# A change to a kernel

A Trainium2 kernel in raw Bass. Each change is traced through the code before it is run; then its result is given, and at the end why.

## The inputs

From the reference program:

~~~python
kernel_name = 'mk_gnn_preln_d2_gnn_r32_af7b15'
~~~

The reference program's inputs, by name, type and shape:

~~~text
x: float32 [3125, 256]
src: int32 [53125]
dst: int32 [53125]
edge_type_2: int32 [53125]
edge_weight: float32 [53125]
L0_gnn_w1: float32 [256, 256]
L0_gnn_gamma1: float32 [256]
L0_gnn_beta1: float32 [256]
L0_gnn_w2: float32 [256, 256]
L0_gnn_eps_weight: float32 [1]
L0_gnn_gamma_h: float32 [256]
L0_gnn_beta_h: float32 [256]
L1_gnn_W_rel: float32 [2, 256, 256]
L1_gnn_b_rel: float32 [2, 256]
L1_gnn_W_ih: float32 [1024, 256]
L1_gnn_b_ih: float32 [1024]
L1_gnn_b_hh: float32 [1024]
L1_gnn_W1: float32 [128, 256]
L1_gnn_b1: float32 [128]
L1_gnn_W2: float32 [128, 128]
L1_gnn_b2: float32 [128]
L1_gnn_W3: float32 [256, 128]
L1_gnn_b3: float32 [256]
~~~

## The kernel

This version passes the check below. Parts that the changes do not touch are left out, as marked.

~~~python
from contextlib import ExitStack
import numpy as np
import concourse.bass as bass
from concourse import mybir
F32 = mybir.dt.float32
BF16 = mybir.dt.bfloat16
I32 = mybir.dt.int32
ALU = mybir.AluOpType
ACT = mybir.ActivationFunctionType
AX_X = mybir.AxisListType.X
ds = bass.ds
P = 128
N = 3125
D = 256
E = 53125
CH = 13
G = 32
GP = G + 2
EG = CH * P
NPAD = G * EG - E
T = 25
TB = 5
NB = T // TB
BN = TB * P
NP = T * P
RUNS = G // 2
BLK = 196
LAST = N - (RUNS - 1) * BLK
HB = BLK // 2
LASTH = LAST - HB
WW = 408
WN = 8
AGW = WW * WN
EPS = 1e-5
assert NPAD >= 0 and RUNS * BLK >= N and AGW >= N + P and T * P >= N
assert GP * CH >= G * CH
COLS = {}
# ... lines 38 to 45 left out
NCOLS = _at
class Steps:
    def __init__(self, eng, sem):
        self.eng, self.sem, self.base, self.n = eng, sem, 0, 0
    def mark(self, ins):
        ins.then_inc(self.sem, 1)
        self.n += 1
    def sync(self):
        self.eng.wait_ge(self.sem, self.base + self.n)
    def enter(self, turn, per):
        self.before = self.base + self.n
        self.per = per
        self.base, self.n = turn * per + self.before, 0
    def leave(self, turns):
        assert self.n == self.per, (self.n, self.per)
        self.base, self.n = self.before + turns * self.per, 0
def wait_alone(eng, sem, value):
    eng.wait_ge(sem, value)
    eng.nop(nofuse=True)
def build(nc, x, edges, weights, firsts, params, out):
    tab = nc.dram_tensor("ln_table", (NP, D), F32, kind="Internal").ap()
    mtab = nc.dram_tensor("message_table", (2 * NP, D), F32, kind="Internal").ap()
    x1d = nc.dram_tensor("layer0_out", (NP, D), F32, kind="Internal").ap()
    with ExitStack() as ctx:
        def sb(name, shape, dt=F32):
            return ctx.enter_context(nc.sbuf_tensor(name, shape, dt))
        def sem(name):
            return ctx.enter_context(nc.semaphore(name))
        ps = ctx.enter_context(nc.psum_tensor("ps", [P, 8, 512], F32))
# ... lines 75 to 77 left out
        h0t = sb("h0t", [P, 2, NP])
        nodes = sb("nodes", [P, 2, AGW])
        deg = sb("deg", [P, AGW])
        msg = sb("msg", [P, 2 * CH, D])
        oh = sb("oh", [P, 2 * CH, P])
        ohb = sb("ohb", [P, 2 * CH, P], BF16)
        ed = sb("ed", [P, GP, 3, CH], I32)
        ew = sb("ew", [P, GP, CH])
        st = sb("st", [P, 2, 3, CH], I32)
        stw = sb("stw", [P, 2, CH])
        bi = sb("bi", [P, GP], I32)
        ones = sb("ones", [P, P], BF16)
        onef = sb("onef", [P, 1])
        yb = sb("yb", [P, 2, BLK])
        lst = sb("lst", [P, TB, 6])
        lm = sb("lm", [P, 2, 6, TB])
        zst = sb("zst", [P, 2, RUNS, 6])
        yst = sb("yst", [P, 2, RUNS, 6])
        bnv = sb("bnv", [P, 2, 2, 2])
        bns = sb("bns", [P, 2, 4, 2])
        bg = sb("bg", [P, 6])
        tmp = sb("tmp", [P, G * CH])
        tmp2 = sb("tmp2", [P, G * CH])
        cnt = sb("cnt", [P, 4])
        badi = sb("badi", [1, 1], I32)
        epsc = sb("epsc", [P, 1])
        flat = h0t[:, :, :].rearrange("p h n -> p (h n)")
        r_sb = flat[:, 0:2 * BN].rearrange("p (h n) -> p h n", h=2)
        h1 = flat[:, 2 * BN:4 * BN].rearrange("p (t d) -> p t d", t=TB)
        h1t = sb("h1t", [P, 2, BN])
        hid = h0[:, 0:10, :].rearrange("p t d -> p (t d)").rearrange("p (r h n) -> p r h n", r=2, h=2)
        mst = h0[:, 10:20, :].rearrange("p (t r) d -> p t r d", r=2)
        at = 0
        def view(n, parts=P):
            nonlocal at
            at += n
            return flat[0:parts, at - n:at]
        gat = view(6 * BLK).rearrange("p (k n) -> p k n", k=6)
        cc = view(6 * BLK).rearrange("p (k h n) -> p k h n", k=3, h=2)
# ... lines 117 to 120 left out
        def col(name):
            return par[:, COLS[name][0]:COLS[name][1]]
# ... lines 123 to 135 left out
        s_var, s_std, s_rstd, s_h0, s_tab = (sem(n) for n in ("s_var", "s_std", "s_rstd", "s_h0", "s_tab"))
        s_tr, s_h0t = sem("s_tr"), sem("s_h0t")
        s_st = [sem(f"s_st{h}") for h in range(2)]
        s_oh = [sem(f"s_oh{h}") for h in range(2)]
        s_slot = [sem(f"s_slot{k}") for k in range(2 * CH)]
        s_sum = [sem(f"s_sum{h}") for h in range(2)]
        s_add = [sem(f"s_add{h}") for h in range(2)]
        s_cnt, s_cntp, s_flag = sem("s_cnt"), sem("s_cntp"), sem("s_flag")
        zs = {n: sem("z_" + n) for n in ("yb", "mm", "cp", "st", "degm", "degs")}
        s_bn = [sem(f"s_bn{k}") for k in range(2)]
        s_bnv = [sem(f"s_bnv{k}") for k in range(2)]
        s_bnd = [sem(f"s_bnd{k}") for k in range(2)]
        s_hr = sem("s_hr")
        s_w2 = [sem(f"s_w2{k}") for k in range(2)]
        s_y = [sem(f"s_y{k}") for k in range(2)]
        s_r, s_ta, s_x1, s_var1, s_std1, s_rstd1, s_h1, s_tb, s_h1t = (
            sem(n) for n in ("s_r", "s_ta", "s_x1", "s_var1", "s_std1", "s_rstd1", "s_h1", "s_tb", "s_h1t"))
        s_l1, s_hid, s_l2, s_l2a, s_m, s_mtab, s_x1d, s_zero = (
            sem(n) for n in ("s_l1", "s_hid", "s_l2", "s_l2a", "s_m", "s_mtab", "s_x1d", "s_zero"))
        ms = {n: sem("m_" + n) for n in (
            "gmm", "gact", "c", "tc", "hn", "w1", "a1", "w2", "a2", "w3", "out", "xb", "st0", "st1")}
        block = ctx.enter_context(nc.Block())
        @block.sync
        def _(sp):
            for b in range(NB):
                sp.dma_start(xh[:, b * TB:(b + 1) * TB, :],
                             x[b * BN:(b + 1) * BN, :].rearrange("(t p) d -> p t d", p=P)).then_inc(s_x[b], 16)
            for b in range(NB):
                sp.wait_ge(s_h0, b + 1)
                sp.dma_start(tab[b * BN:(b + 1) * BN, :].rearrange("(t p) d -> p t d", p=P),
                             h0[:, b * TB:(b + 1) * TB, :]).then_inc(s_tab, 16)
            with sp.Fori(0, NB) as b:
                sp.wait_ge(s_x1, b + 1)
                sp.dma_start(x1d[ds(b * BN, BN), :].rearrange("(t p) d -> p t d", p=P),
                             xh[:, ds(b * TB, TB), :]).then_inc(s_x1d, 16)
                sp.wait_ge(s_m, (b + 1) * TB)
                for r in range(2):
                    sp.dma_start(mtab[ds(b * BN + r * NP, BN), :].rearrange("(t p) d -> p t d", p=P),
                                 mst[:, :, r, :]).then_inc(s_mtab, 16)
            def load_rows(n):
                sp.wait_ge(ms["out"], n)
                sp.dma_start(xb[:, :, :], x1d[ds(n * BLK, BLK), :].rearrange("(a p) d -> p a d", p=HB)
                             ).then_inc(ms["xb"], 16)
            sp.wait_ge(s_x1d, 16 * NB)
            with sp.Fori(0, RUNS - 1) as n:
                load_rows(n)
                sp.wait_ge(ms["out"], n + 1)
                sp.dma_start(out[ds(n * BLK, BLK), :].rearrange("(a p) d -> p a d", p=HB),
                             ost[:, :, :]).then_inc(ms["st0"], 16)
            load_rows(RUNS - 1)
            sp.wait_ge(ms["out"], RUNS)
            at = (RUNS - 1) * BLK
            sp.dma_start(out[at:at + HB, :], ost[:, 0, :]).then_inc(ms["st1"], 16)
            sp.dma_start(out[at + HB:N, :], ost[0:LASTH, 1, :]).then_inc(ms["st1"], 16)
            sp.wait_ge(ms["st0"], 16 * (RUNS - 1))
            sp.wait_ge(ms["st1"], 32)
        @block.gpsimd
        def _(pool):
            pool.memset(ones[:, :], 1.0)
            pool.memset(onef[:, :], 1.0)
            pool.memset(epsc[:, :], EPS)
            pool.memset(nodes[:, :, :], 0.0)
            pool.memset(deg[:, :], 0.0).then_inc(s_const, 1)
            def gathers(h, turn, table, row, written):
                pool.wait_ge(*written)
                wait_alone(pool, s_st[h], turn + 1)
                for c in range(CH):
                    pool.indirect_dma_start(
                        msg[:, h * CH + c, :], None, table,
                        bass.IndirectOffsetOnAxis(ap=st[:, h, row, c:c + 1], axis=0)
                    ).then_inc(s_slot[h * CH + c], 16)
            with pool.Fori(0, RUNS) as i:
                for h in range(2):
                    gathers(h, i, tab, 0, (s_tab, 16 * NB))
            with pool.Fori(0, RUNS) as i:
                for h in range(2):
                    gathers(h, i + RUNS + (1 - h), mtab, 1, (s_mtab, 32 * NB))
        @block.tensor
        def _(pe):
            pe.wait_ge(s_par, 16)
            for t in range(T):
                if t % TB == 0:
                    pe.wait_ge(s_h0, t // TB + 1)
                if t >= 2:
                    pe.wait_ge(s_h0t, t - 1)
                for h in range(2):
                    last = pe.transpose(ps[:, 3 + t % 2, h * P:(h + 1) * P], h0[:, t, h * P:(h + 1) * P], ident)
                last.then_inc(s_tr, 1)
            pe.wait_ge(s_const, 1)
            def products(h, turn, layer, chunks):
                if chunks[0] == 0:
                    pe.wait_ge(s_oh[h], turn + (1 - h) * layer + 1)
                    pe.wait_ge(s_add[h], turn)
                for c in chunks:
                    k = h * CH + c
                    pe.wait_ge(s_slot[k], turn * 16 + 16)
                    pe.matmul(ps[:, h, 0:P], msg[:, k, 0:P], oh[:, k, :], start=(c == 0), stop=(c == CH - 1),
                              skip_group_check=True)
                    last = pe.matmul(ps[:, h, P:2 * P], msg[:, k, P:2 * P], oh[:, k, :], start=False,
                                     stop=(c == CH - 1), skip_group_check=True)
                    if layer == 0:
                        last = pe.matmul(ps[:, h, 2 * P:3 * P], ones[:, :], ohb[:, k, :], start=False,
                                         stop=(c == CH - 1), skip_group_check=True)
                if chunks[-1] == CH - 1:
                    last.then_inc(s_sum[h], 1)
            def z_mm(n, w):
                pe.wait_ge(zs["yb"], n + 1)
                pe.wait_ge(zs["cp"], n)
                for o in range(2):
                    for i in range(2):
                        last = pe.matmul(ps[:, 2, o * BLK:o * BLK + w], w1[:, i, o * P:(o + 1) * P], yb[:, i, 0:w],
                                         start=(i == 0), stop=(i == 1), skip_group_check=True)
                last.then_inc(zs["mm"], 1)
            early, late = list(range(6)), list(range(6, CH))
            def edge_loop(layer, dense):
                o = layer * RUNS
                full = early + late
                products(0, o, layer, full)
                products(1, o, layer, full)
                products(0, 1 + o, layer, full)
                with pe.Fori(1, RUNS - 1) as i:
                    dense(i - 1, BLK, lambda part: products(1, i + o, layer, part), i + o + 1, 0)
                    products(0, i + o + 1, layer, full)
                dense(RUNS - 2, BLK, lambda part: products(1, RUNS - 1 + o, layer, part), RUNS + o, 0)
                dense(RUNS - 1, LAST, None, RUNS + o, RUNS + o)
            def dense0(n, w, more, added_a, added_b):
                if more:
                    more(early)
                z_mm(n, w)
                if more:
                    more(late)
            def count_outside():
                pe.wait_ge(s_cnt, 1)
                pe.matmul(ps[0:1, 5, 0:1], cnt[:, 2:3], onef[:, :], start=True, stop=True).then_inc(s_cntp, 1)
            count_outside()
            edge_loop(0, dense0)
            def w2_mm(n, turn, k, w):
                pe.wait_ge(s_hr, n + 1)
                pe.wait_ge(s_y[k], turn)
                for o in range(2):
                    for i in range(2):
                        last = pe.matmul(ps[:, 6 + k, o * BLK:o * BLK + w], w2[:, i, o * P:(o + 1) * P],
                                         nodes[:, i, ds(n * BLK, w)], start=(i == 0), stop=(i == 1),
                                         skip_group_check=True)
                last.then_inc(s_w2[k], 1)
            with pe.Fori(0, RUNS // 2 - 1) as j:
                for k in range(2):
                    w2_mm(j * 2 + k, j, k, BLK)
            w2_mm(RUNS - 2, RUNS // 2 - 1, 0, BLK)
            w2_mm(RUNS - 1, RUNS // 2 - 1, 1, LAST)
            def to_nodes(b):
                pe.wait_ge(s_r, b + 1)
                pe.wait_ge(s_h1t, b)
                for t in range(TB):
                    for h in range(2):
                        last = pe.transpose(ps[:, 3 + t // 2, (t % 2) * D + h * P:(t % 2) * D + (h + 1) * P],
                                            r_sb[:, h, t * P:(t + 1) * P], ident)
                last.then_inc(s_ta, 1)
            def to_features(b):
                pe.wait_ge(s_h1, b + 1)
                pe.wait_ge(s_x1, b + 1)
                for t in range(TB):
                    for h in range(2):
                        last = pe.transpose(ps[:, 3 + t // 2, (t % 2) * D + h * P:(t % 2) * D + (h + 1) * P],
                                            h1[:, t, h * P:(h + 1) * P], ident)
                last.then_inc(s_tb, 1)
# ... lines 302 to 314 left out
            def second_mm(b, tiles):
                pe.wait_ge(s_hid, b * 8 + 8)
                for t in tiles:
                    pe.wait_ge(s_l2a, b * TB + (t - 1 if t >= 2 else 0))
                    for r in range(2):
                        for i in range(2):
                            last = pe.matmul(ps[:, t % 2, r * D:(r + 1) * D], hid[:, r, i, t * P:(t + 1) * P],
                                             wrel[:, r, i, :], start=(i == 0), stop=(i == 1), skip_group_check=True)
                    last.then_inc(s_l2, 1)
            to_nodes(0)
            to_features(0)
            with pe.Fori(0, NB - 1) as b:
                to_nodes(b + 1)
                first_mm(b)
                second_mm(b, [0, 1])
                to_features(b + 1)
                second_mm(b, [2, 3, 4])
            first_mm(NB - 1)
            second_mm(NB - 1, list(range(TB)))
            def dense1(n, w, more, added_a, added_b):
                if more:
                    more([0])
                pe.wait_ge(s_add[0], added_a)
                if added_b:
                    pe.wait_ge(s_add[1], added_b)
                pe.wait_ge(ms["gact"], n)
                for k in range(6):
                    for i in range(2):
                        last = pe.matmul(ps[:, 3 + k // 2, (k % 2) * BLK:(k % 2) * BLK + w], wih[:, i, k, :],
                                         nodes[:, i, ds(n * BLK, w)], start=(i == 0), stop=(i == 1),
                                         skip_group_check=True)
                last.then_inc(ms["gmm"], 1)
                if more:
                    more([1, 2, 3, 4, 5])
                pe.wait_ge(ms["hn"], n + 1)
                for i in range(2):
                    last = pe.matmul(ps[:, 2, 0:w], m1[:, i, :], cc[:, 2, i, 0:w], start=(i == 0), stop=(i == 1),
                                     skip_group_check=True)
                last.then_inc(ms["w1"], 1)
                if more:
                    more([6, 7, 8])
                pe.wait_ge(ms["a1"], n + 1)
                pe.matmul(ps[:, 2, BLK:BLK + w], m2, mm1[:, 0:w], start=True, stop=True,
                          skip_group_check=True).then_inc(ms["w2"], 1)
                if more:
                    more([9, 10, 11, 12])
                pe.wait_ge(ms["a2"], n + 1)
                pe.wait_ge(ms["out"], n)
                pe.matmul(ps[0:HB, 6, 0:D], mm2[:, 0:HB], m3, start=True, stop=True, skip_group_check=True)
                pe.matmul(ps[0:w - HB, 6, D:2 * D], mm2[:, HB:w], m3, start=True, stop=True,
                          skip_group_check=True).then_inc(ms["w3"], 1)
            edge_loop(1, dense1)
        @block.scalar
        def _(act):
            act.dma_start(ed[:, :, :, :], edges).then_inc(s_edge, 16)
            act.dma_start(bi[:, :], firsts).then_inc(s_edge, 16)
            act.dma_start(ew[:, :, :], weights).then_inc(s_edge, 16)
            act.dma_start(par[:, :], params).then_inc(s_par, 16)
            act.wait_ge(s_const, 1)
            def spread(b, k, var, done, count):
                act.wait_ge(var, count)
                act.activation(lm[:, k, 3, :], lm[:, k, 2, :], ACT.Sqrt, bias=epsc[:, 0:1]).then_inc(done, 1)
            def normal0(b):
                act.wait_ge(s_rstd, b + 1)
                for t in range(TB):
                    last = act.activation(h0[:, b * TB + t, :], xh[:, b * TB + t, :], ACT.Relu,
                                          bias=lm[:, b % 2, 5, t:t + 1], scale=lm[:, b % 2, 4, t:t + 1])
                last.then_inc(s_h0, 1)
            spread(0, 0, s_var, s_std, 1)
            for b in range(NB):
                if b + 1 < NB:
                    spread(b + 1, (b + 1) % 2, s_var, s_std, b + 2)
                normal0(b)
            act.wait_ge(s_par, 16)
            for t in range(T):
                act.wait_ge(s_tr, t + 1)
                act.activation(h0t[:, :, t * P:(t + 1) * P],
                               ps[:, 3 + t % 2, 0:2 * P].rearrange("p (h n) -> p h n", h=2), ACT.Copy,
                               scale=col("eps")[:, 0:1]).then_inc(s_h0t, 1)
            def z_act(n, w):
                act.wait_ge(zs["degm"], n + 1)
                act.activation(deg[:, ds(n * BLK, w)], deg[:, ds(n * BLK, w)], ACT.Sqrt).then_inc(zs["degs"], 1)
                act.wait_ge(zs["mm"], n + 1)
                act.activation(nodes[:, :, ds(n * BLK, w)],
                               ps[:, 2, 0:2 * BLK].rearrange("p (h n) -> p h n", h=2)[:, :, 0:w],
                               ACT.Copy).then_inc(zs["cp"], 1)
# ... lines 401 to 403 left out
            def bn_std(k):
                act.wait_ge(s_bnv[k], 1)
                act.activation(bns[:, k, 0, :], bnv[:, k, :, 1], ACT.Sqrt, bias=epsc[:, 0:1]).then_inc(s_bnd[k], 1)
            bn_std(0)
            act.wait_ge(s_bn[0], 1)
            def relu_z(n, w):
                for h in range(2):
                    last = act.activation(nodes[:, h, ds(n * BLK, w)], nodes[:, h, ds(n * BLK, w)], ACT.Relu,
                                          bias=bns[:, 0, 3, h:h + 1], scale=bns[:, 0, 2, h:h + 1])
                last.then_inc(s_hr, 1)
# ... lines 414 to 418 left out
            def relu_y(b):
                act.wait_ge(s_ta, b)
                for h in range(2):
                    last = act.activation(r_sb[:, h, :], nodes[:, h, ds(b * BN, BN)], ACT.Relu,
                                          bias=bns[:, 1, 3, h:h + 1], scale=bns[:, 1, 2, h:h + 1])
                last.then_inc(s_r, 1)
            def normal1(b, tiles):
                if tiles[0] == 0:
                    act.wait_ge(s_rstd1, b + 1)
                    act.wait_ge(s_tb, b)
                for t in tiles:
                    last = act.activation(h1[:, t, :], xh[:, ds(b * TB + t, 1), :].rearrange("p a d -> p (a d)"),
                                          ACT.Relu, bias=lm[:, 0, 5, t:t + 1], scale=lm[:, 0, 4, t:t + 1])
                if tiles[-1] == TB - 1:
                    last.then_inc(s_h1, 1)
            def hidden(b, ks):
                for k in ks:
                    r, o, c = k // 4, k // 2 % 2, k % 2
                    act.wait_ge(s_l1, b * 8 + k + 1)
                    act.activation(hid[:, r, o, c * (BN // 2):(c + 1) * (BN // 2)], ps[:, 6 + k % 2, 0:BN // 2],
                                   ACT.Relu, bias=brel[:, r, o:o + 1]).then_inc(s_hid, 1)
            def message_relu(b):
                for t in range(TB):
                    act.wait_ge(s_l2a, b * TB + t + 1)
                    act.activation(mst[:, t, :, :], mst[:, t, :, :], ACT.Relu).then_inc(s_m, 1)
# ... lines 444 to 457 left out
            def mlp_act(n, w):
                act.wait_ge(ms["gmm"], n + 1)
                for k in range(6):
                    last = act.activation(gat[:, k, 0:w], ps[:, 3 + k // 2, (k % 2) * BLK:(k % 2) * BLK + w],
                                          ACT.Tanh if k in (2, 3) else ACT.Sigmoid, bias=bg[:, k:k + 1])
                last.then_inc(ms["gact"], 1)
                act.wait_ge(ms["c"], n + 1)
                act.activation(cc[:, 1, :, 0:w], cc[:, 0, :, 0:w], ACT.Tanh).then_inc(ms["tc"], 1)
                act.wait_ge(ms["w1"], n + 1)
                act.activation(mm1[:, 0:w], ps[:, 2, 0:w], ACT.Relu, bias=col("b1")).then_inc(ms["a1"], 1)
                act.wait_ge(ms["w2"], n + 1)
                act.activation(mm2[:, 0:w], ps[:, 2, BLK:BLK + w], ACT.Relu, bias=col("b2")).then_inc(ms["a2"], 1)
            with act.Fori(0, RUNS - 1) as n:
                mlp_act(n, BLK)
            mlp_act(RUNS - 1, LAST)
        @block.vector
        def _(dve):
# ... lines 475 to 481 left out
            dve.wait_ge(s_const, 1)
            def row_moments(k, var):
                me, mo, ve, vo = lst[:, :, 1], lst[:, :, 4], lst[:, :, 2], lst[:, :, 5]
                own.sync()
                dve.tensor_tensor(lm[:, k, 0, :], me, mo, ALU.add)
                dve.tensor_tensor(lm[:, k, 1, :], me, mo, ALU.subtract)
                own.mark(dve.tensor_tensor(lm[:, k, 2, :], ve, vo, ALU.add))
                own.sync()
                dve.tensor_scalar(lm[:, k, 0, :], lm[:, k, 0, :], 0.5, None, ALU.mult)
                own.mark(dve.scalar_tensor_tensor(out=lm[:, k, 1, :], in0=lm[:, k, 1, :], scalar=D / 4.0,
                                                  in1=lm[:, k, 1, :], op0=ALU.mult, op1=ALU.mult))
                own.sync()
                own.mark(dve.tensor_tensor(lm[:, k, 2, :], lm[:, k, 2, :], lm[:, k, 1, :], ALU.add))
                own.sync()
                dve.tensor_scalar(lm[:, k, 2, :], lm[:, k, 2, :], 1.0 / D, None, ALU.mult).then_inc(var, 1)
            def row_scales(k, std, count, done):
                dve.wait_ge(std, count)
                own.mark(dve.reciprocal(lm[:, k, 4, :], lm[:, k, 3, :]))
                own.sync()
                dve.scalar_tensor_tensor(out=lm[:, k, 5, :], in0=lm[:, k, 0, :], scalar=-1.0, in1=lm[:, k, 4, :],
                                         op0=ALU.mult, op1=ALU.mult).then_inc(done, 1)
            for b in range(NB):
                dve.wait_ge(s_x[b], 16)
                if b >= 2:
                    dve.wait_ge(s_h0, b - 1)
                for t in range(TB):
                    last = dve.bn_stats(lst[:, t, :], xh[:, b * TB + t, :])
                own.mark(last)
                row_moments(b % 2, s_var)
                if b >= 1:
                    row_scales((b - 1) % 2, s_std, b, s_rstd)
            row_scales((NB - 1) % 2, s_std, NB, s_rstd)
            def stage(h, turn, g, layer):
                if layer == 0:
                    dve.tensor_copy(stw[:, h, :], ew[:, ds(g, 1), :].rearrange("p a c -> p (a c)"))
                dve.tensor_copy(st[:, h, :, :], ed[:, ds(g, 1), :, :].rearrange("p a k c -> p (a k) c")
                                ).then_inc(s_st[h], 1)
                dve.wait_ge(s_st[h], turn + (1 - h) * layer + 1)
                rel = st[:, h, 2, :].bitcast(F32)
                for c in range(CH):
                    k = h * CH + c
                    if layer == 0:
                        dve.tensor_scalar(oh[:, k, :], iota[:, 0:P], rel[:, c:c + 1], stw[:, h, c:c + 1],
                                          ALU.is_equal, ALU.mult)
                        last = dve.tensor_scalar(ohb[:, k, :], iota[:, 0:P], rel[:, c:c + 1], None, ALU.is_equal)
                    else:
                        last = dve.tensor_scalar(oh[:, k, :], iota[:, 0:P], rel[:, c:c + 1], None, ALU.is_equal)
                last.then_inc(s_oh[h], 1)
            def add(h, turn, g, layer):
                dve.wait_ge(s_sum[h], turn + 1)
                base = dve.value_load(bi[0:1, ds(g, 1)], min_val=0, max_val=N - 1)
                dve.wait_ge(s_add[1 - h], turn + h)
                if layer == 0:
                    dve.tensor_tensor(deg[:, ds(base, P)], deg[:, ds(base, P)], ps[:, h, 2 * P:3 * P], ALU.add)
                win = nodes[:, :, ds(base, P)]
                dve.tensor_tensor(win, win, ps[:, h, 0:2 * P].rearrange("p (h n) -> p h n", h=2), ALU.add
                                  ).then_inc(s_add[h], 1)
            def z_in(n, w):
                dve.wait_ge(zs["mm"], n)
                if w == BLK:
                    dve.wait_ge(s_add[0], n + 2)
                else:
                    dve.wait_ge(s_add[1], RUNS)
                dve.tensor_tensor(yb[:, :, 0:w], nodes[:, :, ds(n * BLK, w)], h0t[:, :, ds(n * BLK, w)],
                                  ALU.add).then_inc(zs["yb"], 1)
                d = deg[:, ds(n * BLK, w)]
                dve.tensor_scalar(d, d, 1.0, None, ALU.max).then_inc(zs["degm"], 1)
            def z_out(n, w):
                wait_alone(dve, zs["degs"], n + 1)
                d = deg[:, ds(n * BLK, w)]
                dve.reciprocal(d, d)
                wait_alone(dve, zs["cp"], n + 1)
                for h in range(2):
                    last = dve.bn_stats(zst[:, h, ds(n, 1), :].rearrange("p a s -> p (a s)"),
                                        nodes[:, h, ds(n * BLK, w)])
                last.then_inc(zs["st"], 1)
            def edge_loop(layer, before, after, per):
                o = layer * RUNS
                stage(0, o, 0, layer)
                stage(1, o, 1, layer)
                if layer == 0:
                    outside()
                add(0, o, 0, layer)
                stage(0, 1 + o, 2, layer)
                add(1, o, 1, layer)
                stage(1, 1 + o, 3, layer)
                add(0, 1 + o, 2, layer)
                stage(0, 2 + o, 4, layer)
                with dve.Fori(1, RUNS - 1) as i:
                    own.enter(i - 1, per)
                    before(i - 1, BLK)
                    add(1, i + o, i * 2 + 1, layer)
                    stage(1, i + o + 1, i * 2 + 3, layer)
                    after(i - 1, BLK)
                    add(0, i + o + 1, i * 2 + 2, layer)
                    stage(0, i + o + 2, i * 2 + 4, layer)
                    own.leave(RUNS - 2)
                before(RUNS - 2, BLK)
                add(1, RUNS - 1 + o, G - 1, layer)
                after(RUNS - 2, BLK)
                before(RUNS - 1, LAST)
                after(RUNS - 1, LAST)
            def outside():
                rel = ed[:, 0:G, 2, :].bitcast(F32)
                t1 = tmp[:, :].rearrange("p (g c) -> p g c", g=G)
                t2 = tmp2[:, :].rearrange("p (g c) -> p g c", g=G)
                own.mark(dve.tensor_scalar(t1, rel, 0.0, None, ALU.is_lt))
                own.sync()
                own.mark(dve.scalar_tensor_tensor(out=t2, in0=rel, scalar=float(P - 1), in1=t1, op0=ALU.is_gt,
                                                  op1=ALU.add))
                own.sync()
                dve.reduce_sum(cnt[:, 0:1], tmp2[:, :], axis=AX_X)
                own.mark(dve.tensor_tensor(tmp[:, 0:G], bi[:, 0:G], col("lim"), ALU.is_lt))
                own.sync()
                own.mark(dve.reduce_sum(cnt[:, 1:2], tmp[:, 0:G], axis=AX_X))
                own.sync()
                dve.tensor_tensor(cnt[:, 2:3], cnt[:, 0:1], cnt[:, 1:2], ALU.add).then_inc(s_cnt, 1)
                dve.wait_ge(s_cntp, 1)
                dve.tensor_scalar(badi[:, :], ps[0:1, 5, 0:1], -float(NPAD), None, ALU.add).then_inc(s_flag, 1)
                for b in range(NB):
                    sl = slice(b * TB, (b + 1) * TB)
                    last = dve.tensor_tensor(xh[:, sl, :], xh[:, sl, :], h0[:, sl, :], ALU.add)
                own.mark(last)
                own.mark(dve.tensor_tensor(bg[:, :], col("bih"), col("bhh"), ALU.add))
            dve.wait_ge(s_par, 16)
            edge_loop(0, z_in, z_out, 0)
            dve.wait_ge(zs["st"], RUNS)
            def bn_scales(k, stats, gamma, beta):
                own.sync()
                for h in range(2):
                    last = dve.bn_aggr(bnv[:, k, h, :], stats[:, h, :, :].rearrange("p r s -> p (r s)"))
                last.then_inc(s_bnv[k], 1)
                dve.wait_ge(s_bnd[k], 1)
                own.mark(dve.reciprocal(bns[:, k, 1, :], bns[:, k, 0, :]))
                own.sync()
                own.mark(dve.tensor_tensor(bns[:, k, 2, :], bns[:, k, 1, :], gamma, ALU.mult))
                own.sync()
                own.mark(dve.tensor_tensor(bns[:, k, 1, :], bnv[:, k, :, 0], bns[:, k, 2, :], ALU.mult))
                own.sync()
                dve.tensor_tensor(bns[:, k, 3, :], beta, bns[:, k, 1, :], ALU.subtract).then_inc(s_bn[k], 1)
            bn_scales(0, zst, col("g1"), col("be1"))
            def y_out(n, turn, k, w):
                dve.wait_ge(s_w2[k], turn + 1)
                y = nodes[:, :, ds(n * BLK, w)]
                d = deg[:, ds(n * BLK, w)]
# ... lines 627 to 630 left out
                last.then_inc(s_y[k], 1)
                wait_alone(dve, s_y[k], turn + 1)
                for h in range(2):
                    last = dve.bn_stats(yst[:, h, ds(n, 1), :].rearrange("p a s -> p (a s)"),
# ... lines 635 to 659 left out
            def features(b):
                dve.wait_ge(s_tb, b + 1)
                for t, k, bank in banks:
                    last = dve.tensor_copy(
                        h1t[:, :, t * P:(t + k) * P].rearrange("p h (t n) -> p t h n", t=k),
                        ps[:, bank, 0:k * D].rearrange("p (t h n) -> p t h n", t=k, h=2))
                last.then_inc(s_h1t, 1)
            def message_bias(b, tiles):
                if tiles[0] == 0:
                    dve.wait_ge(s_mtab, b * 32)
                for t in tiles:
                    dve.wait_ge(s_l2, b * TB + t + 1)
                    dve.tensor_tensor(mst[:, t, :, :], ps[:, t % 2, :].rearrange("p (r d) -> p r d", r=2), brow,
                                      ALU.add).then_inc(s_l2a, 1)
            residual(0)
            features(0)
            with dve.Fori(0, NB - 1) as b:
                own.enter(b, 5)
                residual(b + 1)
                message_bias(b, [0, 1])
                features(b + 1)
                message_bias(b, [2, 3, 4])
                own.leave(NB - 1)
            dve.wait_ge(s_r, NB)
            own.mark(dve.memset(nodes[:, :, :], 0.0))
            message_bias(NB - 1, list(range(TB)))
            def mlp_in(n, w):
                dve.wait_ge(ms["gact"], n + 1)
                dve.tensor_tensor(cc[:, 0, :, 0:w], gat[:, 0:2, 0:w], gat[:, 2:4, 0:w], ALU.mult
                                  ).then_inc(ms["c"], 1)
                dve.wait_ge(ms["tc"], n + 1)
                dve.tensor_tensor(cc[:, 2, :, 0:w], gat[:, 4:6, 0:w], cc[:, 1, :, 0:w], ALU.mult
                                  ).then_inc(ms["hn"], 1)
            def mlp_out(n, w):
                dve.wait_ge(ms["w3"], n + 1)
                dve.wait_ge(ms["xb"], n * 16 + 16)
                dve.wait_ge(ms["st0"], n * 16)
                b3 = col("b3")
                for a, k in ((0, HB), (1, w - HB)):
                    last = dve.tensor_tensor(ost[0:k, a, :], ps[0:k, 6, a * D:(a + 1) * D], b3[0:k, :], ALU.add)
                own.mark(last)
                own.sync()
                for a, k in ((0, HB), (1, w - HB)):
                    last = dve.tensor_tensor(ost[0:k, a, :], ost[0:k, a, :], xb[0:k, a, :], ALU.add)
                last.then_inc(ms["out"], 1)
            edge_loop(1, mlp_in, mlp_out, 1)
def kernel(**inputs):
    import concourse.bacc as _bacc
    from concourse.bass_utils import run_bass_kernel_spmd as _run
    g = {k: np.asarray(v) for k, v in inputs.items()}
    def chunks(a, fill):
        full = np.full(GP * EG, fill, a.dtype)
        full[:E] = a
        return full.reshape(GP, CH, P).transpose(2, 0, 1)
    edges = np.stack([chunks(g["src"], 0), chunks(g["edge_type_2"], 0), chunks(g["dst"], -1)], axis=2)
    firsts = np.zeros(GP, np.int32)
    firsts[:G] = g["dst"][::EG]
    def halves(w):
        return np.ascontiguousarray(w.T).reshape(-1, P, w.shape[0]).transpose(1, 0, 2).reshape(P, -1)
    def cols(v):
        return v.reshape(-1, P).T
    used = [0, 1, 4, 5, 6, 7]
    wih = g["L1_gnn_W_ih"].reshape(8, P, D)[used].reshape(6 * P, D)
    pieces = {
        "w1": halves(g["L0_gnn_w1"]), "w2": halves(g["L0_gnn_w2"]),
        "wrel": np.concatenate([halves(g["L1_gnn_W_rel"][r]) for r in range(2)], axis=1),
        "wih": halves(wih), "m1": halves(g["L1_gnn_W1"]), "m2": halves(g["L1_gnn_W2"]), "m3": halves(g["L1_gnn_W3"]),
        "g1": cols(g["L0_gnn_gamma1"]), "be1": cols(g["L0_gnn_beta1"]),
        "gh": cols(g["L0_gnn_gamma_h"]), "beh": cols(g["L0_gnn_beta_h"]), "brel": cols(g["L1_gnn_b_rel"]),
        "bih": cols(g["L1_gnn_b_ih"])[:, used], "bhh": cols(g["L1_gnn_b_hh"])[:, used],
        "b1": cols(g["L1_gnn_b1"]), "b2": cols(g["L1_gnn_b2"]),
        "eps": np.broadcast_to(g["L0_gnn_eps_weight"][None], (P, 1)),
        "brow": np.broadcast_to(g["L1_gnn_b_rel"].reshape(1, -1), (P, 2 * D)),
        "b3": np.broadcast_to(g["L1_gnn_b3"][None], (P, D)),
        "ident": np.eye(P, dtype=np.float32),
        "iota": np.broadcast_to(np.arange(WW, dtype=np.float32), (P, WW)),
        "lim": np.broadcast_to(np.array([max(k - 1, 0) // 2 * BLK for k in range(G)], np.float32), (P, G)),
    }
    params = np.zeros((P, NCOLS), np.float32)
    for name, (a, b) in COLS.items():
        params[:, a:b] = pieces[name]
    x = np.zeros((NP, D), np.float32)
    x[:N] = g["x"]
    arrays = {
        "x": x,
        "edges": np.ascontiguousarray(edges.astype(np.int32)),
        "weights": np.ascontiguousarray(chunks(g["edge_weight"], 0)),
        "firsts": np.ascontiguousarray(np.broadcast_to(firsts, (P, GP))),
        "params": params,
    }
    nc = _bacc.Bacc("TRN2", target_bir_lowering=False, num_devices=1)
    args = [nc.dram_tensor("in_" + n, a.shape, mybir.dt.from_np(a.dtype), kind="ExternalInput").ap()
            for n, a in arrays.items()]
    out = nc.dram_tensor("out", (N, D), F32, kind="ExternalOutput").ap()
    build(nc, *args, out)
    r = _run(nc, [{"in_" + n: a for n, a in arrays.items()}], core_ids=[0])
    return r.results[0]["out"]
~~~

## The check

Each version is built for the chip and then run in the instruction-level simulator with its race detector on. The run must end, and the outputs must be finite and agree with the reference within bounds. A version can fail by a data race, a semaphore race, a deadlock, NaN or inf, wrong values, a read of memory that it has not written, or a refusal by the build. The simulator fills memory that was never written with NaN and refuses most reads of bytes that still belong to an earlier tile. The race detector takes semaphore waits and drains, with what follows from them, as order. Queue order serves between TensorE's matmuls and transposes, except in the row-tile case below; on another engine it does not order a compute instruction's write after an earlier compute instruction's read, whatever the distance. It also counts as data races, when nothing orders them, two engines on one PSUM bank and 32-partition quadrant, reads included; two matmuls from different row tiles of one tiling mode into one bank and quadrant; and two Pool instructions in which different Q7 cores both read or both write the same 16 partitions, the cores being counted from each operand's start partition. A wait on an engine's compute instruction covers its earlier compute instructions. Most reads of SBUF or PSUM bytes last written under another tensor's name are refused, padding included.

## Change 1, to the kernel above

~~~diff
--- before.py
+++ after.py
@@ -90,7 +90,7 @@
         onef = sb("onef", [P, 1])
         yb = sb("yb", [P, 2, BLK])
         lst = sb("lst", [P, TB, 6])
-        lm = sb("lm", [P, 2, 6, TB])
+        lm = sb("lm", [P, NB, 6, TB])
         zst = sb("zst", [P, 2, RUNS, 6])
         yst = sb("yst", [P, 2, RUNS, 6])
         bnv = sb("bnv", [P, 2, 2, 2])
@@ -101,6 +101,7 @@
         cnt = sb("cnt", [P, 4])
         badi = sb("badi", [1, 1], I32)
         epsc = sb("epsc", [P, 1])
+        woff = sb("woff", [P, 1])
         flat = h0t[:, :, :].rearrange("p h n -> p (h n)")
         r_sb = flat[:, 0:2 * BN].rearrange("p (h n) -> p h n", h=2)
         h1 = flat[:, 2 * BN:4 * BN].rearrange("p (t d) -> p t d", t=TB)
@@ -154,6 +155,22 @@
             sem(n) for n in ("s_l1", "s_hid", "s_l2", "s_l2a", "s_m", "s_mtab", "s_x1d", "s_zero"))
         ms = {n: sem("m_" + n) for n in (
             "gmm", "gact", "c", "tc", "hn", "w1", "a1", "w2", "a2", "w3", "out", "xb", "st0", "st1")}
+        g_slot = [sem(f"g_slot{c}") for c in range(CH)]
+        g_st, g_oh, g_sum, g_add, g_off = (
+            sem(n) for n in ("g_st", "g_oh", "g_sum", "g_add", "g_off"))
+        def branch(eng, general, ordered):
+            eng.wait_ge(s_flag, 1)
+            outside = eng.value_load(badi[0:1, 0:1], min_val=0, max_val=1 << 17)
+            with eng.If(outside > 0):
+                general()
+            with eng.Else():
+                ordered()
+        def windows(eng, layer, group, window=None):
+            with eng.Fori(0, T) as w:
+                if window:
+                    window(w)
+                with eng.Fori(0, G) as g:
+                    group(w, g, w * G + g + layer * T * G)
         block = ctx.enter_context(nc.Block())
         @block.sync
         def _(sp):
@@ -204,12 +221,21 @@
                         msg[:, h * CH + c, :], None, table,
                         bass.IndirectOffsetOnAxis(ap=st[:, h, row, c:c + 1], axis=0)
                     ).then_inc(s_slot[h * CH + c], 16)
-            with pool.Fori(0, RUNS) as i:
-                for h in range(2):
-                    gathers(h, i, tab, 0, (s_tab, 16 * NB))
-            with pool.Fori(0, RUNS) as i:
-                for h in range(2):
-                    gathers(h, i + RUNS + (1 - h), mtab, 1, (s_mtab, 32 * NB))
+            def gather_all(layer, table, written):
+                def group(w, g, t):
+                    pool.wait_ge(*written)
+                    wait_alone(pool, g_st, t + 1)
+                    for c in range(CH):
+                        pool.indirect_dma_start(
+                            msg[:, c, :], None, table,
+                            bass.IndirectOffsetOnAxis(ap=st[:, 0, layer, c:c + 1], axis=0)).then_inc(g_slot[c], 16)
+                windows(pool, layer, group)
+            def gather_runs(layer, table, written):
+                with pool.Fori(0, RUNS) as i:
+                    for h in range(2):
+                        gathers(h, i + (RUNS + 1 - h) * layer, table, layer, written)
+            for layer, table, written in ((0, tab, (s_tab, 16 * NB)), (1, mtab, (s_mtab, 32 * NB))):
+                branch(pool, lambda: gather_all(layer, table, written), lambda: gather_runs(layer, table, written))
         @block.tensor
         def _(pe):
             pe.wait_ge(s_par, 16)
@@ -226,9 +252,13 @@
                 if chunks[0] == 0:
                     pe.wait_ge(s_oh[h], turn + (1 - h) * layer + 1)
                     pe.wait_ge(s_add[h], turn)
+                last = chunk_products(h, layer, chunks, s_slot, turn * 16 + 16)
+                if chunks[-1] == CH - 1:
+                    last.then_inc(s_sum[h], 1)
+            def chunk_products(h, layer, chunks, slots, landed):
                 for c in chunks:
                     k = h * CH + c
-                    pe.wait_ge(s_slot[k], turn * 16 + 16)
+                    pe.wait_ge(slots[k], landed)
                     pe.matmul(ps[:, h, 0:P], msg[:, k, 0:P], oh[:, k, :], start=(c == 0), stop=(c == CH - 1),
                               skip_group_check=True)
                     last = pe.matmul(ps[:, h, P:2 * P], msg[:, k, P:2 * P], oh[:, k, :], start=False,
@@ -236,8 +266,13 @@
                     if layer == 0:
                         last = pe.matmul(ps[:, h, 2 * P:3 * P], ones[:, :], ohb[:, k, :], start=False,
                                          stop=(c == CH - 1), skip_group_check=True)
-                if chunks[-1] == CH - 1:
-                    last.then_inc(s_sum[h], 1)
+                return last
+            def sum_all(layer):
+                def group(w, g, t):
+                    pe.wait_ge(g_oh, t + 1)
+                    pe.wait_ge(g_add, t)
+                    chunk_products(0, layer, range(CH), g_slot, t * 16 + 16).then_inc(g_sum, 1)
+                windows(pe, layer, group)
             def z_mm(n, w):
                 pe.wait_ge(zs["yb"], n + 1)
                 pe.wait_ge(zs["cp"], n)
@@ -254,9 +289,9 @@
                 products(1, o, layer, full)
                 products(0, 1 + o, layer, full)
                 with pe.Fori(1, RUNS - 1) as i:
-                    dense(i - 1, BLK, lambda part: products(1, i + o, layer, part), i + o + 1, 0)
+                    dense(i - 1, BLK, lambda part: products(1, i + o, layer, part), i + o + 1, None)
                     products(0, i + o + 1, layer, full)
-                dense(RUNS - 2, BLK, lambda part: products(1, RUNS - 1 + o, layer, part), RUNS + o, 0)
+                dense(RUNS - 2, BLK, lambda part: products(1, RUNS - 1 + o, layer, part), RUNS + o, None)
                 dense(RUNS - 1, LAST, None, RUNS + o, RUNS + o)
             def dense0(n, w, more, added_a, added_b):
                 if more:
@@ -268,7 +303,12 @@
                 pe.wait_ge(s_cnt, 1)
                 pe.matmul(ps[0:1, 5, 0:1], cnt[:, 2:3], onef[:, :], start=True, stop=True).then_inc(s_cntp, 1)
             count_outside()
-            edge_loop(0, dense0)
+            def general0():
+                sum_all(0)
+                with pe.Fori(0, RUNS - 1) as n:
+                    z_mm(n, BLK)
+                z_mm(RUNS - 1, LAST)
+            branch(pe, general0, lambda: edge_loop(0, dense0))
             def w2_mm(n, turn, k, w):
                 pe.wait_ge(s_hr, n + 1)
                 pe.wait_ge(s_y[k], turn)
@@ -334,8 +374,9 @@
             def dense1(n, w, more, added_a, added_b):
                 if more:
                     more([0])
-                pe.wait_ge(s_add[0], added_a)
-                if added_b:
+                if added_a is not None:
+                    pe.wait_ge(s_add[0], added_a)
+                if added_b is not None:
                     pe.wait_ge(s_add[1], added_b)
                 pe.wait_ge(ms["gact"], n)
                 for k in range(6):
@@ -363,7 +404,13 @@
                 pe.matmul(ps[0:HB, 6, 0:D], mm2[:, 0:HB], m3, start=True, stop=True, skip_group_check=True)
                 pe.matmul(ps[0:w - HB, 6, D:2 * D], mm2[:, HB:w], m3, start=True, stop=True,
                           skip_group_check=True).then_inc(ms["w3"], 1)
-            edge_loop(1, dense1)
+            def general1():
+                sum_all(1)
+                pe.wait_ge(g_add, 2 * T * G)
+                with pe.Fori(0, RUNS - 1) as n:
+                    dense1(n, BLK, None, None, None)
+                dense1(RUNS - 1, LAST, None, None, None)
+            branch(pe, general1, lambda: edge_loop(1, dense1))
         @block.scalar
         def _(act):
             act.dma_start(ed[:, :, :, :], edges).then_inc(s_edge, 16)
@@ -378,12 +425,12 @@
                 act.wait_ge(s_rstd, b + 1)
                 for t in range(TB):
                     last = act.activation(h0[:, b * TB + t, :], xh[:, b * TB + t, :], ACT.Relu,
-                                          bias=lm[:, b % 2, 5, t:t + 1], scale=lm[:, b % 2, 4, t:t + 1])
+                                          bias=lm[:, b, 5, t:t + 1], scale=lm[:, b, 4, t:t + 1])
                 last.then_inc(s_h0, 1)
             spread(0, 0, s_var, s_std, 1)
             for b in range(NB):
                 if b + 1 < NB:
-                    spread(b + 1, (b + 1) % 2, s_var, s_std, b + 2)
+                    spread(b + 1, b + 1, s_var, s_std, b + 2)
                 normal0(b)
             act.wait_ge(s_par, 16)
             for t in range(T):
@@ -502,21 +549,21 @@
                                          op0=ALU.mult, op1=ALU.mult).then_inc(done, 1)
             for b in range(NB):
                 dve.wait_ge(s_x[b], 16)
-                if b >= 2:
-                    dve.wait_ge(s_h0, b - 1)
                 for t in range(TB):
                     last = dve.bn_stats(lst[:, t, :], xh[:, b * TB + t, :])
                 own.mark(last)
-                row_moments(b % 2, s_var)
+                row_moments(b, s_var)
                 if b >= 1:
-                    row_scales((b - 1) % 2, s_std, b, s_rstd)
-            row_scales((NB - 1) % 2, s_std, NB, s_rstd)
+                    row_scales(b - 1, s_std, b, s_rstd)
+            row_scales(NB - 1, s_std, NB, s_rstd)
             def stage(h, turn, g, layer):
                 if layer == 0:
                     dve.tensor_copy(stw[:, h, :], ew[:, ds(g, 1), :].rearrange("p a c -> p (a c)"))
                 dve.tensor_copy(st[:, h, :, :], ed[:, ds(g, 1), :, :].rearrange("p a k c -> p (a k) c")
                                 ).then_inc(s_st[h], 1)
                 dve.wait_ge(s_st[h], turn + (1 - h) * layer + 1)
+                one_hots(h, layer).then_inc(s_oh[h], 1)
+            def one_hots(h, layer):
                 rel = st[:, h, 2, :].bitcast(F32)
                 for c in range(CH):
                     k = h * CH + c
@@ -526,7 +573,7 @@
                         last = dve.tensor_scalar(ohb[:, k, :], iota[:, 0:P], rel[:, c:c + 1], None, ALU.is_equal)
                     else:
                         last = dve.tensor_scalar(oh[:, k, :], iota[:, 0:P], rel[:, c:c + 1], None, ALU.is_equal)
-                last.then_inc(s_oh[h], 1)
+                return last
             def add(h, turn, g, layer):
                 dve.wait_ge(s_sum[h], turn + 1)
                 base = dve.value_load(bi[0:1, ds(g, 1)], min_val=0, max_val=N - 1)
@@ -536,9 +583,11 @@
                 win = nodes[:, :, ds(base, P)]
                 dve.tensor_tensor(win, win, ps[:, h, 0:2 * P].rearrange("p (h n) -> p h n", h=2), ALU.add
                                   ).then_inc(s_add[h], 1)
-            def z_in(n, w):
+            def z_in(n, w, general=False):
                 dve.wait_ge(zs["mm"], n)
-                if w == BLK:
+                if general:
+                    dve.wait_ge(g_add, T * G)
+                elif w == BLK:
                     dve.wait_ge(s_add[0], n + 2)
                 else:
                     dve.wait_ge(s_add[1], RUNS)
@@ -546,7 +595,7 @@
                                   ALU.add).then_inc(zs["yb"], 1)
                 d = deg[:, ds(n * BLK, w)]
                 dve.tensor_scalar(d, d, 1.0, None, ALU.max).then_inc(zs["degm"], 1)
-            def z_out(n, w):
+            def z_out(n, w, general=False):
                 wait_alone(dve, zs["degs"], n + 1)
                 d = deg[:, ds(n * BLK, w)]
                 dve.reciprocal(d, d)
@@ -559,8 +608,6 @@
                 o = layer * RUNS
                 stage(0, o, 0, layer)
                 stage(1, o, 1, layer)
-                if layer == 0:
-                    outside()
                 add(0, o, 0, layer)
                 stage(0, 1 + o, 2, layer)
                 add(1, o, 1, layer)
@@ -581,6 +628,38 @@
                 after(RUNS - 2, BLK)
                 before(RUNS - 1, LAST)
                 after(RUNS - 1, LAST)
+            def general(layer, before, after):
+                dve.memset(woff[:, :], -float(P)).then_inc(g_off, 1)
+                def window(w):
+                    dve.wait_ge(g_off, w + layer * (T + 1) + 1)
+                    dve.tensor_scalar(woff[:, :], woff[:, :], float(P), None, ALU.add).then_inc(g_off, 1)
+                    wait_alone(dve, g_off, w + layer * (T + 1) + 2)
+                def group(w, g, t):
+                    dve.tensor_copy(stw[:, 0, :], ew[:, ds(g, 1), :].rearrange("p a c -> p (a c)"))
+                    dve.scalar_tensor_tensor(
+                        out=st[:, 0, 2, :].bitcast(F32),
+                        in0=ed[:, ds(g, 1), 2, :].rearrange("p a c -> p (a c)").bitcast(F32), scalar=woff[:, 0:1],
+                        in1=bi[:, ds(g, 1)].broadcast_to([P, CH]), op0=ALU.subtract, op1=ALU.add)
+                    dve.tensor_copy(st[:, 0, 0:2, :], ed[:, ds(g, 1), 0:2, :].rearrange("p a k c -> p (a k) c")
+                                    ).then_inc(g_st, 1)
+                    dve.wait_ge(g_st, t + 1)
+                    one_hots(0, layer).then_inc(g_oh, 1)
+                    dve.wait_ge(g_sum, t + 1)
+                    if layer == 0:
+                        d = deg[:, ds(w * P, P)]
+                        dve.tensor_tensor(d, d, ps[:, 0, 2 * P:3 * P], ALU.add)
+                    win = nodes[:, :, ds(w * P, P)]
+                    dve.tensor_tensor(win, win, ps[:, 0, 0:2 * P].rearrange("p (h n) -> p h n", h=2), ALU.add
+                                      ).then_inc(g_add, 1)
+                    wait_alone(dve, g_add, t + 1)
+                windows(dve, layer, group, window)
+                with dve.Fori(0, RUNS - 1) as n:
+                    own.enter(n, layer)
+                    before(n, BLK, True)
+                    after(n, BLK, True)
+                    own.leave(RUNS - 1)
+                before(RUNS - 1, LAST, True)
+                after(RUNS - 1, LAST, True)
             def outside():
                 rel = ed[:, 0:G, 2, :].bitcast(F32)
                 t1 = tmp[:, :].rearrange("p (g c) -> p g c", g=G)
@@ -604,7 +683,9 @@
                 own.mark(last)
                 own.mark(dve.tensor_tensor(bg[:, :], col("bih"), col("bhh"), ALU.add))
             dve.wait_ge(s_par, 16)
-            edge_loop(0, z_in, z_out, 0)
+            outside()
+            own.sync()
+            branch(dve, lambda: general(0, z_in, z_out), lambda: edge_loop(0, z_in, z_out, 0))
             dve.wait_ge(zs["st"], RUNS)
             def bn_scales(k, stats, gamma, beta):
                 own.sync()
@@ -683,14 +764,14 @@
             dve.wait_ge(s_r, NB)
             own.mark(dve.memset(nodes[:, :, :], 0.0))
             message_bias(NB - 1, list(range(TB)))
-            def mlp_in(n, w):
+            def mlp_in(n, w, general=False):
                 dve.wait_ge(ms["gact"], n + 1)
                 dve.tensor_tensor(cc[:, 0, :, 0:w], gat[:, 0:2, 0:w], gat[:, 2:4, 0:w], ALU.mult
                                   ).then_inc(ms["c"], 1)
                 dve.wait_ge(ms["tc"], n + 1)
                 dve.tensor_tensor(cc[:, 2, :, 0:w], gat[:, 4:6, 0:w], cc[:, 1, :, 0:w], ALU.mult
                                   ).then_inc(ms["hn"], 1)
-            def mlp_out(n, w):
+            def mlp_out(n, w, general=False):
                 dve.wait_ge(ms["w3"], n + 1)
                 dve.wait_ge(ms["xb"], n * 16 + 16)
                 dve.wait_ge(ms["st0"], n * 16)
@@ -702,7 +783,7 @@
                 for a, k in ((0, HB), (1, w - HB)):
                     last = dve.tensor_tensor(ost[0:k, a, :], ost[0:k, a, :], xb[0:k, a, :], ALU.add)
                 last.then_inc(ms["out"], 1)
-            edge_loop(1, mlp_in, mlp_out, 1)
+            branch(dve, lambda: general(1, mlp_in, mlp_out), lambda: edge_loop(1, mlp_in, mlp_out, 1))
 def kernel(**inputs):
     import concourse.bacc as _bacc
     from concourse.bass_utils import run_bass_kernel_spmd as _run
~~~

### Trace

1. The diff, hunk by hunk.
- `lm` grows from 2 to `NB` = 5 slots (360 bytes per partition more), and `woff` [P,1] is new.
- New semaphores `g_slot` (13), `g_st`, `g_oh`, `g_sum`, `g_add`, `g_off`, and helpers `branch` and `windows`.
- Pool: `gather_all` is new, `gather_runs` holds the old loops, and both go through `branch`.
- PE: `products` is split into `products` and `chunk_products`; `sum_all` (bank 0), `general0` and `general1` are new; `added_b` 0 becomes None.
- ACT: slot `b` of `lm` replaces `b % 2`.
- DVE: `wait_ge(s_h0, b - 1)` is removed, `one_hots` is split out, `z_in`/`z_out`/`mlp_in`/`mlp_out` take `general`, and `outside()` moves ahead of the edge loop, followed by `own.sync()`.
- DVE: `general` is new, and both edge loops go through `branch`.

2. The `lm` slots. Does the removed `s_h0` wait leave a write after a read open? It guarded slot `b % 2` against ACT still reading batch b-2. Now b = 0..4 use slots 0..4, `row_moments(b, s_var)` and `spread(b + 1, b + 1, ...)` agree on the slot, and `normal0` reads `lm[:, b, 5]` and `lm[:, b, 4]`.
The one shared buffer left is `lst`. Batch b+1's `bn_stats` rewrites it after batch b's three reads, and the third of those is marked and waited for by `own.sync()` in `row_moments`. This closes. Layer 1 reuses slot 0 long after all five `s_h0` increments; `residual` is left out and cannot be traced.

3. The moved `outside()`. Does it now overwrite `xh` while ACT is still reading it? The `xh += h0` adds come after `dve.wait_ge(s_cntp, 1)`. PE issues the count matmul after its transposes, the t = 20 group of which waits `s_h0 >= 5`. So all of ACT's `normal0` reads are behind that wait.
Can it hang? PE needs `s_cnt`, which DVE posts before waiting for `s_cntp`, and ACT's `s_h0t` evacuations wait in their loop only for `s_tr`. There is no cycle. Bank 5 is apart from the transposes' banks 3 and 4. The in-place add reads `h0` while the SP stores of `tab` also read it, which is two reads.

4. Which branch runs? `NPAD` = 32*13*128 - 53125 = 53248 - 53125 = 123. The pads carry dst -1, so their relative index is negative and is counted by `is_lt`, 123 in all. Then `badi` = 123 + real outsiders - 123.
The version before the change had only the ordered path and passed, and that path handles neither an edge outside its 128-wide window nor a group starting below `lim`. So the outsiders are 0, `badi` is 0, `outside > 0` is false, and every branching engine takes Else. All of them wait `s_flag >= 1`, which the producer of `badi` posts, before their `value_load`; nothing printed rewrites `badi`.

5. Layer 0 in Else. Pool: `gathers(h, i + (RUNS + 1 - h) * layer, ...)` with layer 0 gives turn i; with layer 1 it gives i + 16 + (1 - h), the old expression. Row = layer gives rows 0 and 1, as before.
`products` waits `slots[k]` at `turn * 16 + 16`, the same value, and the last matmul still increments `s_sum[h]`. `one_hots(h, layer).then_inc(s_oh[h], 1)` puts the increment on the same last instruction. `dense1` with None skips only the `s_add[1]` wait that 0 skipped before. `dense1(RUNS - 1)` gets `RUNS + o` = 32, not None, so that wait stands.

6. The Python-side counter `own`. `Steps` keeps `base` and `n` while the code is being traced, and `sync` emits `wait_ge(self.sem, self.base + self.n)`. Both arms of `branch` are traced, one after the other, on the same `own`; only one runs. Does the state after tracing `general()` still fit the Else arm?
Layer 0: `own.enter(n, layer)` has per = 0, `z_in` and `z_out` contain no `own.mark`, and `leave` adds 15 * 0. `base + n` is unchanged, so the Else arm starts from the true count. Layer 0 closes for that reason.

7. Layer 1, with B as the real count of `own` at the branch. Tracing `general(1, mlp_in, mlp_out)` comes first:
- `own.enter(n, 1)` sets before = B and base = n + B.
- `mlp_out` holds one `own.mark(last)`, so n = 1 and the assertion in `leave` passes.
- `own.leave(RUNS - 1)` sets base = B + 15 and n = 0.
- `after(RUNS - 1, LAST, True)` marks once more, so base + n = B + 16.

`branch` then opens `eng.Else()` and calls `ordered()` with nothing that puts `own` back. `edge_loop(1, mlp_in, mlp_out, 1)` calls `own.enter(i - 1, per)`: before = B + 16, base = (i - 1) + B + 16.
In the first trip i = 1, `after(0, BLK)` runs `mlp_out`: `own.mark(last)` makes n = 1, and `own.sync()` waits for B + 17. At run time the increments of the If arm never happened, so the semaphore stands at B and then reaches B + 1.

8. Could anything else lift that semaphore? `own.mark` increments come from DVE instructions only, DVE issues in order, and it is itself stopped at the wait. The next mark lies after it. So the wait for B + 17 is never met; the shortfall is 16 in the first trip, and later trips are not reached.
Does some earlier wait in the layer 1 Else arm use `own`? `stage` and `add` wait only on `s_st`, `s_sum` and `s_add`, and `mlp_in` waits `gact` and `tc`. The first `own.sync()` is therefore the one in `mlp_out(0)`.

9. What follows from the stall. `ms["out"]` stays at 0 because the final add of `mlp_out` is never issued. SP waits `ms["out"] >= 1` before the first store, PE waits `ms["out"] >= n` for n = 1 ahead of the bank 6 matmuls, and so the kernel cannot end. No schedule escapes it, since the semaphore's maximum is fixed.

10. Remaining places.
- The `general` arms are not executed here, so `woff`, `g_slot` and the others touch no data in the checked run.
- `scalar_tensor_tensor` in `group` takes three SBUF operands with a per-partition pointer scalar, all starting at partition 0, so the quadrant rule of the Trainium skill's VectorE page does not bite.
- No GpSimd instruction touches PSUM. PE, Pool and DVE each load `badi` from SBUF.
- The 18 added semaphores join roughly a hundred visible ones, below the 256 on the core that the Trainium skill's overview gives, of which some are reserved.
- SBUF growth is 364 bytes; the total cannot be formed with allocations left out.
- `first_mm` and `y_out` are left out in part and bear on none of this.

11. Weighing. The moved `outside`, the `lm` slots and the rewritten turns all close. The counter left 16 ahead by tracing the unexecuted arm does not: the first `own.sync()` in layer 1's `mlp_out` waits for a count that only the untaken branch would supply. The forecast is a hang in the second layer, with no earlier fault found on the printed lines.

Verdict before the run: it deadlocks (chance of passing: 4 in 100).

### Result

The version deadlocked.

~~~text
DeadlockException: Deadlock detected!
simulate(): machine quiescent with 16 timeline(s) still parked — deadlock:
  core 0 I-120: parked on SemWait { wait: SyncWait { sync_type: semaphore, id: 198, ant_name: Some("m_out"), wait_mode: sem_ge_reg, wait_value: None, wait_reg: Some("SP_tmp_117") }, receive_overhead_ns: 0 }
  core 0 I-1573: parked on SemWait { wait: SyncWait { sync_type: semaphore, id: 149, ant_name: Some("s_add0"), wait_mode: sem_ge_reg, wait_value: None, wait_reg: Some("PE_tmp_1558") }, receive_overhead_ns: 12 }
  core 0 I-2111: parked on SemWait { wait: SyncWait { sync_type: semaphore, id: 188, ant_name: Some("m_gmm"), wait_mode: sem_ge_reg, wait_value: None, wait_reg: Some("Activation_tmp_2108") }, receive_overhead_ns: 8 }
  core 0 I-3475: parked on SemWait { wait: SyncWait { sync_type: semaphore, id: 107, ant_name: Some("s_dve"), wait_mode: sem_ge_reg, wait_value: None, wait_reg: Some("DVE_tmp_3472") }, receive_overhead_ns: 7 }
[cut]
~~~

## Trying a fix

Step 7 found this fault. The message's last printed line, I-3475, is its `own.sync()`: `s_dve`, id 149's `s_add0` on PE, `m_gmm` on Activation and `m_out` on SP are parked behind it. The message is cut. Layer 1's `ordered` arm needs `own` as it stood before `general` was traced.

~~~diff
--- before.py
+++ after.py
@@ -784,5 +784,9 @@
                     last = dve.tensor_tensor(ost[0:k, a, :], ost[0:k, a, :], xb[0:k, a, :], ALU.add)
                 last.then_inc(ms["out"], 1)
-            branch(dve, lambda: general(1, mlp_in, mlp_out), lambda: edge_loop(1, mlp_in, mlp_out, 1))
+            marked = own.base, own.n
+            def ordered1():
+                own.base, own.n = marked
+                edge_loop(1, mlp_in, mlp_out, 1)
+            branch(dve, lambda: general(1, mlp_in, mlp_out), ordered1)
 def kernel(**inputs):
     import concourse.bacc as _bacc
~~~

The Else arm now starts from B, so the first `own.sync()` in `mlp_out` waits for B + 1, which its own mark supplies. Both arms end at B + 16, and layer 0's arms mark nothing. No instruction, semaphore or byte is added. The remaining risk is a race or wrong value that the stall hid, chiefly around `lm` slot 0, whose layer 1 use is partly left out. The printed orders close, so a pass is likely. Chance of passing: 90 in 100.

The patched version passed the check.

The pass confirms that layer 1's Else arm, traced from the restored count, gets past `own.sync()`, and that the stall hid no other fault on the path that ran. It does not test `general`, and the patched version was not run on a chip. The patch cures the fault and gives up nothing; saving and restoring inside `general` would serve too. The lines that define `own` are left out, but the patch alters only the counts that `own` waits for in layer 1's Else arm, and the parked `s_dve` wait is gone; that ties `own` to `s_dve`. The text before the run lists `s_dve` among the waits parked behind `own.sync()`; the `s_dve` wait is that `own.sync()`, and only the other three printed waits stand behind it.

## Why change 1 failed

The deciding rule is in the code: `sync` emits `self.base + self.n` as it stands while the code is traced, so a wait must not count increments from an arm that is not taken. Before the change there was one path, and each mark that was traced was also executed. A chip would hang too; the Trainium skill's page on hangs names unsatisfiable semaphore waits.

The trace in hindsight. Steps 6 to 8 decided it: B + 17 wanted against B + 1 reached, 16 short, as the parked `s_dve` wait and the pass of the patched version bear out.

Step 9 is wrong on PE: "PE waits `ms["out"] >= n` for n = 1 ahead of the bank 6 matmuls". PE does not get that far. In `dense1(1)` it first meets `pe.wait_ge(s_add[0], added_a)` with 2 + 16 + 1 = 19, while turns 16 and 17 leave the count at 18; the message shows PE on `s_add0`.

The parked `s_add0` and `s_dve` waits settle step 4's inference that Else runs. Step 8 assumed the left-out definition of `own`; the message's `s_dve` fits it. The trace named no second fault, and the patched version showed none.

To carry over. When a change traces two runtime arms one after the other through a build-time semaphore counter, check that the second arm is traced from the counter's value at the branch: it must be put back unless the first arm adds nothing, as in layer 0. Where a wait after the branch uses the counter, check also that both arms add the same number of increments and that the counter then stands at that total.
